# A change to a kernel

A Trainium2 kernel in raw Bass. Each change is traced through the code before it is run; then its result is given, and at the end why.

## The inputs

The reference program's inputs, by name, type and shape:

~~~text
L0_attn_x: float32 [1, 2048, 128]
L0_attn_Wq: float32 [128, 128]
L0_attn_Wk: float32 [128, 128]
L0_attn_Wv: float32 [128, 256]
L0_attn_Wg: float32 [128, 256]
L0_attn_Wgk1: float32 [128, 16]
L0_attn_Wgk2: float32 [16, 128]
L0_attn_bgk2: float32 [128]
L0_attn_Wo: float32 [256, 128]
L0_attn_g_norm_weight: float32 [64]
L0_ffn_Wr: float32 [128, 8]
L0_ffn_br: float32 [8]
L0_ffn_W1: float32 [8, 128, 512]
L0_ffn_b1: float32 [8, 512]
L0_ffn_W2: float32 [8, 512, 128]
L0_ffn_b2: float32 [8, 128]
~~~

## The kernel

This version passes the check below. Parts that the changes do not touch are left out, as marked.

~~~python
from contextlib import ExitStack
import concourse.bass as bass
from concourse import mybir
F32 = mybir.dt.float32
ACT = mybir.ActivationFunctionType
ALU = mybir.AluOpType
AX_X = mybir.AxisListType.X
P = 128
HEADS = 4
EPS = 1e-5
GATE_NORMALIZER = 16.0
GROUP = 512
SUB = 64
SAFE = 40.0
BIG = 3.0e38
def build(nc, x, Wq, Wk, Wv, Wg, Wgk1, Wgk2, bgk2, Wo, g_norm, Wr, br, W1, b1, W2, b2, out):
    _, N, D = x.shape
    R = Wgk1.shape[1]
    DV = Wv.shape[1]
    E = Wr.shape[1]
    H = W1.shape[2]
    dk = P // HEADS
    dv = DV // HEADS
    T = N // P
    NG = N // GROUP
    TG = GROUP // P
    SG_ = GROUP // SUB
    NS = N // SUB
    HC = H // P
    DVC = DV // P
# ... lines 31 to 33 left out
    with ExitStack() as ctx:
        def sb(name, shape, dt=F32):
            return ctx.enter_context(nc.sbuf_tensor(name, shape, dt))
        def sem(name):
            return ctx.enter_context(nc.semaphore(name))
        x_sb = sb("x_sb", [P, T, D])
# ... lines 40 to 48 left out
        wr_sb = sb("wr_sb", [P, E])
        br_sb = sb("br_sb", [P, E])
# ... lines 51 to 55 left out
        ident = sb("ident", [P, P])
        causal = sb("causal", [P, P])
        head_mask = sb("head_mask", [P, HEADS, dv])
# ... lines 59 to 63 left out
        wo_sb = sb("wo_sb", [P, DVC, D])
        qT = sb("qT", [P, N])
        kT = sb("kT", [P, N])
        zb = sb("zb", [P, GROUP])
        soft = sb("soft", [P, GROUP])
        gT = sb("gT", [P, N])
# ... lines 70 to 80 left out
        qm = sb("qm", [P, N])
        km = sb("km", [P, N])
        qc = sb("qc", [P, N])
        kc = sb("kc", [P, N])
        qx = sb("qx", [P, T, SUB])
        kx = sb("kx", [P, T, SUB])
        v_sb = sb("v_sb", [P, T, DV])
        gate = sb("gate", [P, T, DV])
        aT = sb("aT", [P, 2, HEADS, P])
        kcT = sb("kcT", [P, 2, P])
        state = sb("state", [P, 2, dv])
        state_bd = sb("state_bd", [P, 2, HEADS, dv])
        sq = sb("sq", [P, DV])
        ms = sb("ms", [P, 2, HEADS])
        rms = sb("rms", [P, 2, HEADS])
        rrms = sb("rrms", [P, 2, HEADS])
        og = sb("og", [P, 2, DV])
        oT = sb("oT", [P, 2, DVC, P])
        res = sb("res", [P, 2, D])
        stats = sb("stats", [P, 2, 6])
        mv = sb("mv", [P, 2, 2])
        std = sb("std", [P, 2, 1])
        rstd = sb("rstd", [P, 2, 1])
        x1 = sb("x1", [P, T, D])
        x1T = xT
        score = sb("score", [P, T, E])
        hit = sb("hit", [P, T, E])
        pri = sb("pri", [P, T, E])
        first = sb("first", [P, T, E])
        second = sb("second", [P, T, E])
        score2 = sb("score2", [P, T, E])
        top1 = sb("top1", [P, T])
        top2 = sb("top2", [P, T])
        best = sb("best", [P, T])
        gap = sb("gap", [P, T])
        egap = sb("egap", [P, T])
        wsum = sb("wsum", [P, T])
        wt1 = sb("wt1", [P, T])
        wt2 = sb("wt2", [P, T])
        weight = sb("weight", [P, T, E])
        weightT = kT[0:E, :]
        assert 2 * HC * GROUP == T * DV and 2 * T * D == T * DV
        hT = gate[:, :, :].rearrange("p t v -> p (t v)").rearrange("p (b j c) -> p b j c", b=2, j=HC)
        acc = v_sb[:, 0:T // 2, :].rearrange("p t v -> p (t v)").rearrange("p (t d) -> p t d", d=D)
        result = v_sb[:, T // 2:T, :].rearrange("p t v -> p (t v)").rearrange("p (t d) -> p t d", d=D)
        fstats = sb("fstats", [P, T, 6])
        fmv = sb("fmv", [P, T, 2])
        fstd = sb("fstd", [P, T, 1])
        frstd = sb("frstd", [P, T, 1])
        bank = [ctx.enter_context(nc.psum_tensor(f"bank{i}", [P, 512], F32)) for i in range(8)]
        s_x = [sem(f"x_loaded{g}") for g in range(NG)]
        s_gatew = sem("gate_weights_loaded")
        s_projw = sem("projection_weights_loaded")
        s_vgw = sem("value_weights_loaded")
        s_wo = sem("wo_loaded")
        s_router = sem("router_loaded")
        s_b1 = sem("b1_loaded")
        s_ffn1 = sem("w1_loaded")
        s_ffn2 = sem("w2_loaded")
        s_stored = sem("stored")
        s_const = sem("constants_made")
        s_seed = sem("constants_zeroed")
        s_dinit = sem("vector_buffers_set")
        s_job = sem("projection_in_psum")
        s_jact = sem("act_emptied_bank")
        s_jdve = sem("dve_emptied_bank")
        s_wo2 = sem("wo_scaled")
        s_abs = sem("abs_done")
        s_exp = sem("exp_done")
        s_soft = sem("softplus_done")
        s_g = sem("gate_log_done")
        s_cum = sem("cumsum_done")
        s_dist0 = sem("distance_done")
        s_rest = sem("rest_done")
        s_dist = sem("distance_clamped")
        s_eq = sem("decay_factors_done")
        s_small = sem("block_factors_done")
        s_scq = sem("block_scales_done")
        s_qm = sem("qm_done")
# ... lines 160 to 190 left out
        s_route_in = sem("score_kept")
# ... lines 192 to 200 left out
        s_ye = sem("expert_out_in_psum")
        s_acc = sem("acc_added")
        s_fst = sem("final_stats")
        s_fmv = sem("final_mean_var")
        s_fve = sem("final_var_eps")
        s_fstd = sem("final_std")
        s_frs = sem("final_rstd")
        s_res2 = sem("result_done")
        jobs = []
        for g in range(NG):
            jobs.append(("xT", g, "dve"))
            if g == 0:
                jobs += [("wgk1T", 0, "dve"), ("wgk", 0, "dve")]
            jobs += [("z", g, "dve"), ("q", g, "act"), ("k", g, "act")]
        jobs.append(("b1T", 0, "dve"))
        for g in range(2 * NG):
            jobs += [("v", g, "dve"), ("g", g, "act")]
        at = {job[:2]: i for i, job in enumerate(jobs)}
        def emptied(i):
            engine = jobs[i][2]
            return (s_jact if engine == "act" else s_jdve), sum(j[2] == engine for j in jobs[:i + 1])
        def bank_of(kind, g):
            return bank[at[kind, g] % 8]
        n_act = sum(j[2] == "act" for j in jobs)
        n_dve = len(jobs) - n_act
        def sub3(ap, n):
            return ap.rearrange("p (n c) -> p n c", c=n)
        def wide(ap, n):
            return ap.unsqueeze(2).to_broadcast([ap.shape[0], ap.shape[1], n])
        FFN = [(e, g) for e in range(E) for g in range(NG)]
        block = ctx.enter_context(nc.Block())
        @block.sync
        def _(sp):
            for g in range(NG):
                sp.dma_start(x_sb[:, g * TG:(g + 1) * TG, :], x_tok[:, g * TG:(g + 1) * TG, :]).then_inc(s_x[g], 16)
            sp.dma_start(wv_sb[:, :], Wv).then_inc(s_vgw, 16)
            sp.dma_start(wg_sb[:, :], Wg).then_inc(s_vgw, 16)
            sp.dma_start(wo_in[:, :, :], Wo.rearrange("(c p) d -> p c d", p=P)).then_inc(s_wo, 16)
            for c in range(DVC * P // dv // DVC):
                sp.dma_start(gnorm_sb[c * dv:(c + 1) * dv, :], g_norm.rearrange("(p a) -> p a", a=1)).then_inc(s_wo, 16)
            sp.dma_start(w1_sb[:, :, :], W1.rearrange("e p h -> p e h")).then_inc(s_ffn1, 16)
            sp.dma_start(w2_sb[:, :, :, :], W2.rearrange("e (j p) d -> p e j d", p=P)).then_inc(s_ffn2, 16)
            for g in range(NG):
                sp.wait_ge(s_res2, (g + 1) * TG)
                sp.dma_start(out_tok[:, g * TG:(g + 1) * TG, :], result[:, g * TG:(g + 1) * TG, :]).then_inc(s_stored, 16)
            sp.wait_ge(s_stored, 16 * NG)
        @block.gpsimd
        def _(pool):
            pool.memset(ident[:, :], 0.0).then_inc(s_seed, 1)
            pool.memset(causal[:, :], 1.0).then_inc(s_seed, 1)
            pool.memset(head_mask[:, :, :], 0.0).then_inc(s_seed, 1)
            pool.wait_ge(s_seed, 3)
            pool.affine_select(out=ident[:, :], in_=ident[:, :], compare_op=ALU.not_equal, fill=1.0,
                               base=0, pattern=[[-1, P]], channel_multiplier=1).then_inc(s_const, 1)
            pool.affine_select(out=causal[:, :], in_=causal[:, :], compare_op=ALU.is_ge, fill=0.0,
                               base=0, pattern=[[1, P]], channel_multiplier=-1).then_inc(s_const, 1)
            for h in range(HEADS):
                pool.wait_ge(s_const, 2 + h)
                pool.memset(head_mask[h * dk:(h + 1) * dk, h, :], 1.0).then_inc(s_const, 1)
            pool.wait_ge(s_const, 2 + HEADS)
            pool.iota(rank_e[:, :], pattern=[[-1, E]], base=E, channel_multiplier=0,
                      allow_small_or_imprecise_dtypes=True).then_inc(s_const, 1)
            for g in range(NG):
                c = slice(g * GROUP, (g + 1) * GROUP)
                n = slice(g * SG_, (g + 1) * SG_)
                pool.wait_ge(s_eq, 2 * (g + 1))
                pool.wait_ge(s_jact, emptied(at["k", g])[1])
                pool.tensor_tensor(km[:, c], kT[:, c], ek[:, :], ALU.mult).then_inc(s_km, 1)
                pool.wait_ge(s_km, g + 1)
                pool.wait_ge(s_scq, 4 * (g + 1))
                pool.tensor_tensor(sub3(kc[:, c], SUB), sub3(km[:, c], SUB), wide(sck[:, n], SUB), ALU.mult).then_inc(s_kc, 1)
                pool.wait_ge(s_small, 3 * (g + 1))
                pool.tensor_tensor(kx[:, g * TG:(g + 1) * TG, :], sub3(km[:, c], SUB)[:, 0::2, :],
                                   wide(er[:, n][:, 0::2], SUB), ALU.mult).then_inc(s_kc, 1)
            for t in range(1, T):
                pool.wait_ge(s_state, t)
                if t >= 3:
                    pool.wait_ge(s_o, t - 2)
                pool.tensor_tensor(state_bd[:, t % 2, :, :],
                                   state[:, (t - 1) % 2, :].unsqueeze(1).to_broadcast([P, HEADS, dv]),
                                   head_mask[:, :, :], ALU.mult).then_inc(s_bd, 1)
        @block.scalar
        def _(act):
# ... lines 284 to 293 left out
            for g in range(NG):
# ... lines 295 to 300 left out
                act.wait_ge(s_abs, g + 1)
                act.activation(soft[:, :], soft[:, :], ACT.Exp, scale=-1.0).then_inc(s_exp, 1)
                act.wait_ge(s_exp, g + 1)
                act.activation(soft[:, :], soft[:, :], ACT.Ln, bias=1.0).then_inc(s_soft, 1)
                act.wait_ge(s_job, at["q", g] + 1)
                act.activation(qT[:, c], bank_of("q", g)[:, :], ACT.Copy, scale=float(dk) ** -0.5).then_inc(s_jact, 1)
                act.wait_ge(s_job, at["k", g] + 1)
                act.activation(kT[:, c], bank_of("k", g)[:, :], ACT.Copy).then_inc(s_jact, 1)
                act.wait_ge(s_cum, g + 1)
                act.wait_ge(s_rest, g + 1)
                cg = sub3(cum[:, c], SUB)
                act.activation(em[:, n], cg[:, :, SUB // 2 - 1], ACT.Exp, scale=1 / GATE_NORMALIZER).then_inc(s_small, 1)
                act.activation(er[:, n], rest[:, n], ACT.Exp, scale=1 / GATE_NORMALIZER).then_inc(s_small, 1)
                act.activation(et[:, n], cg[:, :, SUB - 1], ACT.Exp, scale=1 / GATE_NORMALIZER).then_inc(s_small, 1)
                act.wait_ge(s_dist, g + 1)
                if g:
                    act.wait_ge(s_qm, g)
                    act.wait_ge(s_km, g)
                act.activation(eq[:, :], dist[:, :], ACT.Exp, scale=1 / GATE_NORMALIZER).then_inc(s_eq, 1)
                act.activation(ek[:, :], dist[:, :], ACT.Exp, scale=-1 / GATE_NORMALIZER).then_inc(s_eq, 1)
            for g in range(2 * NG):
                act.wait_ge(s_job, at["g", g] + 1)
                act.activation(gate[:, 2 * g:2 * g + 2, :], bank_of("g", g)[:, :].rearrange("p (t v) -> p t v", v=DV),
                               ACT.Silu).then_inc(s_jact, 1)
            def copy_kcT(t):
                act.wait_ge(s_kt, t + 1)
                if t >= 2:
                    act.wait_ge(s_kv, t - 1)
                act.activation(kcT[:, t % 2, :], bank[6][:, 0:P], ACT.Copy).then_inc(s_kcT, 1)
            def square_o(t):
                act.wait_ge(s_o, t + 1)
                if t >= 1:
                    act.wait_ge(s_ms0, t)
                act.activation(sq[:, :], bank[4 + t % 2][:, 0:DV], ACT.Square).then_inc(s_sq, 1)
            def root(t):
                act.wait_ge(s_ms, t + 1)
                act.activation(rms[:, t % 2, :], ms[:, t % 2, :], ACT.Sqrt).then_inc(s_rms, 1)
            def copy_oT(t):
                act.wait_ge(s_ot, t + 1)
                if t >= 2:
                    act.wait_ge(s_y, t - 1)
                act.activation(oT[:, t % 2, :, :], bank[6][:, 0:DV].rearrange("p (c t) -> p c t", t=P),
                               ACT.Copy).then_inc(s_oT, 1)
            def std_of(t):
                act.wait_ge(s_veps, t + 1)
                act.activation(std[:, t % 2, :], mv[:, t % 2, 1:2], ACT.Sqrt).then_inc(s_std, 1)
            for i in range(T + 4):
                if i < T:
                    copy_kcT(i)
                if 0 <= i - 1 < T:
                    square_o(i - 1)
                    root(i - 1)
                if 0 <= i - 2 < T:
                    copy_oT(i - 2)
                if 0 <= i - 3 < T:
                    std_of(i - 3)
            act.wait_ge(s_route, 12)
            act.activation(egap[:, :], gap[:, :], ACT.Exp).then_inc(s_egap, 1)
            for k, (e, g) in enumerate(FFN):
                for j in range(0, HC, 2):
                    act.wait_ge(s_h, k * HC + j + 1)
                    if k >= 2:
                        act.wait_ge(s_ye, (k - 1) * TG)
                    act.activation(hT[:, k % 2, j, :], bank[j][:, :], ACT.Relu, bias=b1_sb[:, e, j:j + 1]).then_inc(s_ha, 1)
            for t in range(T):
                act.wait_ge(s_fve, t + 1)
                act.activation(fstd[:, t, :], fmv[:, t, 1:2], ACT.Sqrt).then_inc(s_fstd, 1)
        @block.vector
        def _(dve):
            dve.memset(seg[:, :], 1.0).then_inc(s_dinit, 1)
            dve.memset(aT[:, :, :, :], 0.0).then_inc(s_dinit, 1)
            dve.wait_ge(s_dinit, 2)
            dve.memset(seg[:, 0::SUB], 0.0).then_inc(s_dinit, 1)
            def empty(kind, g, dst):
                dve.wait_ge(s_job, at[kind, g] + 1)
                rows, cols = dst.shape[0], 1
                return dst, bank_of(kind, g)
            for g in range(NG):
                c = slice(g * GROUP, (g + 1) * GROUP)
                n = slice(g * SG_, (g + 1) * SG_)
                dve.wait_ge(s_job, at["xT", g] + 1)
                dve.tensor_copy(xT[:, c], bank_of("xT", g)[:, :]).then_inc(s_jdve, 1)
                if g == 0:
                    dve.wait_ge(s_job, at["wgk1T", 0] + 1)
                    dve.tensor_copy(wgk1T[:, :], bank_of("wgk1T", 0)[0:R, 0:P]).then_inc(s_jdve, 1)
                    dve.wait_ge(s_job, at["wgk", 0] + 1)
                    dve.tensor_copy(wgk[:, :], bank_of("wgk", 0)[:, 0:P]).then_inc(s_jdve, 1)
                dve.wait_ge(s_job, at["z", g] + 1)
                if g:
                    dve.wait_ge(s_abs, g)
                    dve.wait_ge(s_g, g)
                dve.tensor_scalar(zb[:, :], bank_of("z", g)[:, :], bgk2_sb[:, 0:1], None, ALU.add).then_inc(s_jdve, 1)
                dve.wait_ge(s_soft, g + 1)
                dve.wait_ge(s_jdve, emptied(at["z", g])[1])
                dve.scalar_tensor_tensor(gT[:, c], zb[:, :], 0.0, soft[:, :], ALU.min, ALU.subtract).then_inc(s_g, 1)
                dve.wait_ge(s_g, g + 1)
                dve.wait_ge(s_dinit, 3)
                dve.tensor_tensor_scan(cum[:, c], seg[:, :], gT[:, c], 0.0, ALU.mult, ALU.add).then_inc(s_cum, 1)
                dve.wait_ge(s_cum, g + 1)
                cg = sub3(cum[:, c], SUB)
                dve.tensor_tensor(rest[:, n], cg[:, :, SUB - 1], cg[:, :, SUB // 2 - 1], ALU.subtract).then_inc(s_rest, 1)
                if g:
                    dve.wait_ge(s_eq, 2 * g)
                dve.tensor_tensor(sub3(dist[:, :], SUB), cg, wide(cg[:, :, SUB // 2 - 1], SUB), ALU.subtract).then_inc(s_dist0, 1)
                dve.wait_ge(s_dist0, g + 1)
                dve.tensor_scalar(dist[:, :], dist[:, :], SAFE * GATE_NORMALIZER, -SAFE * GATE_NORMALIZER,
                                  ALU.min, ALU.max).then_inc(s_dist, 1)
                dve.wait_ge(s_small, 3 * (g + 1))
                pair = lambda a: a[:, n].rearrange("p (t two) -> p t two", two=2)
                dve.tensor_copy(pair(scq)[:, :, 0], pair(em)[:, :, 0]).then_inc(s_scq, 1)
                dve.tensor_tensor(pair(scq)[:, :, 1], pair(em)[:, :, 1], pair(et)[:, :, 0], ALU.mult).then_inc(s_scq, 1)
                dve.tensor_copy(pair(sck)[:, :, 1], pair(er)[:, :, 1]).then_inc(s_scq, 1)
                dve.tensor_tensor(pair(sck)[:, :, 0], pair(er)[:, :, 0], pair(et)[:, :, 1], ALU.mult).then_inc(s_scq, 1)
                dve.tensor_tensor(tile_decay[:, g * TG:(g + 1) * TG], pair(et)[:, :, 0], pair(et)[:, :, 1], ALU.mult).then_inc(s_qc, 1)
                dve.wait_ge(s_eq, 2 * g + 1)
                dve.wait_ge(s_jact, emptied(at["q", g])[1])
                dve.tensor_tensor(qm[:, c], qT[:, c], eq[:, :], ALU.mult).then_inc(s_qm, 1)
                dve.wait_ge(s_qm, g + 1)
                dve.wait_ge(s_scq, 4 * (g + 1))
                dve.tensor_tensor(sub3(qc[:, c], SUB), sub3(qm[:, c], SUB), wide(scq[:, n], SUB), ALU.mult).then_inc(s_qc, 1)
                dve.tensor_tensor(qx[:, g * TG:(g + 1) * TG, :], sub3(qm[:, c], SUB)[:, 1::2, :],
                                  wide(em[:, n][:, 1::2], SUB), ALU.mult).then_inc(s_qc, 1)
                if g == 0:
                    dve.wait_ge(s_wo, 16 * (1 + P // dv))
                    dve.tensor_scalar(wo_sb[:, :, :], wo_in[:, :, :], gnorm_sb[:, 0:1], None, ALU.mult).then_inc(s_wo2, 1)
            dve.wait_ge(s_job, at["b1T", 0] + 1)
            dve.tensor_copy(b1_sb[:, :, :].rearrange("p e j -> p (e j)"), bank_of("b1T", 0)[:, 0:E * HC]).then_inc(s_jdve, 1)
            for g in range(2 * NG):
                dve.wait_ge(s_job, at["v", g] + 1)
                dve.tensor_copy(v_sb[:, 2 * g:2 * g + 2, :], bank_of("v", g)[:, :].rearrange("p (t v) -> p t v", v=DV)).then_inc(s_jdve, 1)
            def mask_scores(t):
                dve.wait_ge(s_a, t + 1)
                dve.wait_ge(s_const, 2)
                if t >= 2:
                    dve.wait_ge(s_o, t - 1)
                for lo, hi, c0 in ((0, SUB, 0), (SUB, P, SUB)):
                    for h in range(HEADS):
                        dve.tensor_tensor(aT[lo:hi, t % 2, h, c0:P], bank[h][lo:hi, c0:P], causal[lo:hi, c0:P],
                                          ALU.mult).then_inc(s_aT, 1)
            def update_state(t):
                dve.wait_ge(s_kv, t + 1)
                if t >= 2:
                    dve.wait_ge(s_bd, t - 1)
                if t == 0:
                    dve.tensor_copy(state[:, 0, :], bank[7][:, 0:dv]).then_inc(s_state, 1)
                else:
                    dve.wait_ge(s_state, t)
                    dve.scalar_tensor_tensor(state[:, t % 2, :], state[:, (t - 1) % 2, :], tile_decay[:, t:t + 1],
                                             bank[7][:, 0:dv], ALU.mult, ALU.add).then_inc(s_state, 1)
            def norm_gate(t):
                dve.wait_ge(s_sq, t + 1)
                dve.tensor_reduce(ms[:, t % 2, :], sq[:, :].rearrange("p (h v) -> p h v", v=dv), AX_X, ALU.add).then_inc(s_ms0, 1)
                dve.wait_ge(s_ms0, t + 1)
                dve.tensor_scalar(ms[:, t % 2, :], ms[:, t % 2, :], 1.0 / dv, EPS, ALU.mult, ALU.add).then_inc(s_ms, 1)
                dve.wait_ge(s_rms, t + 1)
                dve.reciprocal(rrms[:, t % 2, :], rms[:, t % 2, :]).then_inc(s_rr, 1)
                dve.wait_ge(s_rr, t + 1)
                if t >= 2:
                    dve.wait_ge(s_ot, t - 1)
                for h in range(HEADS):
                    v = slice(h * dv, (h + 1) * dv)
                    dve.scalar_tensor_tensor(og[:, t % 2, v], bank[4 + t % 2][:, v], rrms[:, t % 2, h:h + 1],
                                             gate[:, t, v], ALU.mult, ALU.mult).then_inc(s_og, 1)
            def layer_norm1(t):
                b = t % 2
                dve.wait_ge(s_y, t + 1)
                dve.tensor_tensor(res[:, b, :], bank[4 + (t + 1) % 2][:, 0:D], x_sb[:, t, :], ALU.add).then_inc(s_res, 1)
                dve.wait_ge(s_res, t + 1)
                dve.bn_stats(stats[:, b, :], res[:, b, :]).then_inc(s_st, 1)
                dve.wait_ge(s_st, t + 1)
                dve.bn_aggr(mv[:, b, :], stats[:, b, :]).then_inc(s_mv, 1)
                dve.wait_ge(s_mv, t + 1)
                dve.tensor_scalar(mv[:, b, 1:2], mv[:, b, 1:2], EPS, None, ALU.add).then_inc(s_veps, 1)
            def layer_norm1_end(t):
                b = t % 2
                dve.wait_ge(s_std, t + 1)
                dve.reciprocal(rstd[:, b, :], std[:, b, :]).then_inc(s_rstd, 1)
                dve.wait_ge(s_rstd, t + 1)
                dve.tensor_scalar(x1[:, t, :], res[:, b, :], mv[:, b, 0:1], rstd[:, b, :], ALU.subtract, ALU.mult).then_inc(s_x1, 1)
            def take_x1T(t):
                dve.wait_ge(s_xt, t + 1)
                dve.tensor_copy(x1T[:, t * P:(t + 1) * P], bank[7][:, 0:P]).then_inc(s_x1T, 1)
            def take_scores(t):
                dve.wait_ge(s_sc, t + 1)
                if t == 0:
                    dve.wait_ge(s_router, 48)
                dve.tensor_tensor(score[:, t, :], bank[7][:, 0:E], br_sb[:, :], ALU.add).then_inc(s_route_in, 1)
            for i in range(T + 7):
                if i < T:
                    mask_scores(i)
                if 0 <= i - 1 < T:
                    update_state(i - 1)
                    norm_gate(i - 1)
                if 0 <= i - 3 < T:
                    layer_norm1(i - 3)
                    layer_norm1_end(i - 3)
                if 0 <= i - 4 < T:
                    take_x1T(i - 4)
                if 0 <= i - 5 < T:
                    take_scores(i - 5)
            step = [0]
            def chain(ins):
                step[0] += 1
                ins.then_inc(s_route, 1)
                dve.wait_ge(s_route, step[0])
            dve.wait_ge(s_route_in, T)
            dve.wait_ge(s_const, 7)
            rank = rank_e[:, :].unsqueeze(1).to_broadcast([P, T, E])
            def pick(scores, top, one_hot):
                chain(dve.tensor_reduce(top[:, :], scores[:, :, :], AX_X, ALU.max))
                chain(dve.tensor_tensor(hit[:, :, :], scores[:, :, :], wide(top[:, :], E), ALU.is_equal))
                chain(dve.tensor_tensor(pri[:, :, :], hit[:, :, :], rank, ALU.mult))
                chain(dve.tensor_reduce(best[:, :], pri[:, :, :], AX_X, ALU.max))
                chain(dve.tensor_tensor(one_hot[:, :, :], pri[:, :, :], wide(best[:, :], E), ALU.is_equal))
            pick(score, top1, first)
            chain(dve.scalar_tensor_tensor(score2[:, :, :], first[:, :, :], -BIG, score[:, :, :], ALU.mult, ALU.add))
# ... lines 517 to 524 left out
            chain(dve.tensor_tensor(second[:, :, :], second[:, :, :], wide(wt2[:, :], E), ALU.mult))
            dve.tensor_tensor(weight[:, :, :], first[:, :, :], second[:, :, :], ALU.add).then_inc(s_weight, 1)
            for g in range(NG):
                dve.wait_ge(s_wt, g + 1)
                dve.tensor_copy(weightT[:, g * GROUP:(g + 1) * GROUP], bank[6][0:E, :]).then_inc(s_wT, 1)
                dve.wait_ge(s_bias, g + 1)
                dve.tensor_tensor(acc[:, g * TG:(g + 1) * TG, :], bank[7][:, :].rearrange("p (t d) -> p t d", d=D),
                                  x1[:, g * TG:(g + 1) * TG, :], ALU.add).then_inc(s_acc0, 1)
            def hidden(k):
                e, g = FFN[k]
                for j in range(1, HC, 2):
                    dve.wait_ge(s_h, k * HC + j + 1)
                    if k >= 2:
                        dve.wait_ge(s_ye, (k - 1) * TG)
                    dve.tensor_scalar(hT[:, k % 2, j, :], bank[j][:, :], b1_sb[:, e, j:j + 1], 0.0, ALU.add, ALU.max).then_inc(s_hd, 1)
            def accumulate(k):
                e, g = FFN[k]
                for u in range(TG):
                    t = g * TG + u
                    dve.wait_ge(s_ye, k * TG + u + 1)
                    if u == 0:
                        if e:
                            dve.wait_ge(s_acc, (k - NG + 1) * TG)
                        else:
                            dve.wait_ge(s_acc0, NG)
                    dve.scalar_tensor_tensor(acc[:, t, :], bank[4 + (k * TG + u) % 4][:, 0:D], weight[:, t, e:e + 1],
                                             acc[:, t, :], ALU.mult, ALU.add).then_inc(s_acc, 1)
            hidden(0)
            for k in range(len(FFN)):
# ... lines 554 to 556 left out
                if FFN[k][0] == E - 1:
                    for u in range(TG):
                        t = FFN[k][1] * TG + u
                        dve.wait_ge(s_acc, k * TG + u + 1)
                        dve.bn_stats(fstats[:, t, :], acc[:, t, :]).then_inc(s_fst, 1)
                        dve.wait_ge(s_fst, t + 1)
                        dve.bn_aggr(fmv[:, t, :], fstats[:, t, :]).then_inc(s_fmv, 1)
                        dve.wait_ge(s_fmv, t + 1)
                        dve.tensor_scalar(fmv[:, t, 1:2], fmv[:, t, 1:2], EPS, None, ALU.add).then_inc(s_fve, 1)
            for t in range(T):
                dve.wait_ge(s_fstd, t + 1)
                dve.reciprocal(frstd[:, t, :], fstd[:, t, :]).then_inc(s_frs, 1)
                dve.wait_ge(s_frs, t + 1)
                dve.tensor_scalar(result[:, t, :], acc[:, t, :], fmv[:, t, 0:1], frstd[:, t, :], ALU.subtract, ALU.mult).then_inc(s_res2, 1)
        @block.tensor
        def _(pe):
            mm = nc.tensor.matmul
            def job(kind, g):
                i = at[kind, g]
                if i >= 8:
                    pe.wait_ge(*emptied(i - 8))
                b = bank[i % 8]
                c = slice(g * GROUP, (g + 1) * GROUP)
                if kind == "xT":
                    pe.wait_ge(s_x[g], 16)
                    if g == 0:
                        pe.wait_ge(s_const, 1)
                    for u in range(TG):
                        last = nc.tensor.transpose(b[:, u * P:(u + 1) * P], x_sb[:, g * TG + u, :], ident[:, :])
                elif kind == "wgk1T":
                    pe.wait_ge(s_gatew, 48)
                    last = nc.tensor.transpose(b[0:R, 0:P], wgk1_sb[:, :], ident[:, :])
                elif kind == "b1T":
                    pe.wait_ge(s_b1, 16)
                    last = nc.tensor.transpose(b[:, 0:E * HC], b1_in[:, :], ident[0:E * HC, 0:E * HC])
                elif kind == "wgk":
                    pe.wait_ge(*emptied(at["wgk1T", 0]))
                    last = mm(b[:, 0:P], wgk1T[:, :], wgk2_sb[:, :], start=True, stop=True)
                elif kind == "z":
                    pe.wait_ge(*emptied(at["xT", g]))
                    pe.wait_ge(*emptied(at["wgk", 0]))
                    last = mm(b[:, :], wgk[:, :], xT[:, c], start=True, stop=True)
                elif kind in ("q", "k"):
                    if g == 0:
                        pe.wait_ge(s_projw, 32)
                    last = mm(b[:, :], (wq_sb if kind == "q" else wk_sb)[:, :], xT[:, c], start=True, stop=True)
                else:
                    if g == 0:
                        pe.wait_ge(s_vgw, 32)
                    w = wv_sb if kind == "v" else wg_sb
                    for u in range(2):
                        t = 2 * g + u
                        last = mm(b[:, u * DV:(u + 1) * DV], xT[:, t * P:(t + 1) * P], w[:, :], start=True, stop=True)
                last.then_inc(s_job, 1)
            for kind, g, _ in jobs:
                job(kind, g)
            pe.wait_ge(s_jact, n_act)
            pe.wait_ge(s_jdve, n_dve)
            def scores(t):
                g = t // TG
# ... lines 617 to 630 left out
                for h in range(HEADS):
                    r = slice(h * dk, (h + 1) * dk)
                    last = mm(bank[h][SUB:P, SUB:P], km[r, c + SUB:c + P], qm[r, c + SUB:c + P], start=True, stop=True)
                last.then_inc(s_a, 1)
                if t:
                    pe.wait_ge(s_kcT, t)
                if t >= 3:
                    pe.wait_ge(s_oT, t - 2)
                nc.tensor.transpose(bank[6][:, 0:P], kc[:, c:c + P], ident[:, :]).then_inc(s_kt, 1)
            def update(t):
                pe.wait_ge(s_kcT, t + 1)
                if t:
                    pe.wait_ge(s_state, t)
                if t >= 4:
                    pe.wait_ge(s_x1T, t - 3)
                if t >= 5:
                    pe.wait_ge(s_route_in, t - 4)
                for h in range(HEADS):
                    last = mm(bank[7][h * dk:(h + 1) * dk, 0:dv], kcT[:, t % 2, h * dk:(h + 1) * dk],
                              v_sb[:, t, h * dv:(h + 1) * dv], start=True, stop=True)
                last.then_inc(s_kv, 1)
# ... lines 652 to 666 left out
            def transpose_o(t):
                pe.wait_ge(s_og, HEADS * (t + 1))
                pe.wait_ge(s_kcT, min(t + 3, T))
                if t:
                    pe.wait_ge(s_oT, t)
                for c in range(DVC):
                    last = nc.tensor.transpose(bank[6][:, c * P:(c + 1) * P], og[:, t % 2, c * P:(c + 1) * P], ident[:, :])
                last.then_inc(s_ot, 1)
            def project_out(t):
                if t == 0:
                    pe.wait_ge(s_wo2, 1)
                pe.wait_ge(s_oT, t + 1)
                pe.wait_ge(s_og, HEADS * min(t + 2, T))
                for c in range(DVC):
                    last = mm(bank[4 + (t + 1) % 2][:, 0:D], oT[:, t % 2, c, :], wo_sb[:, c, :],
                              start=(c == 0), stop=(c == DVC - 1))
                last.then_inc(s_y, 1)
            def transpose_x1(t):
                pe.wait_ge(s_x1, t + 1)
                pe.wait_ge(s_state, min(t + 4, T))
                if t >= 1:
                    pe.wait_ge(s_x1T, t)
                if t >= 2:
                    pe.wait_ge(s_route_in, t - 1)
                nc.tensor.transpose(bank[7][:, 0:P], x1[:, t, :], ident[:, :]).then_inc(s_xt, 1)
            def route(t):
                if t == 0:
                    pe.wait_ge(s_router, 48)
                pe.wait_ge(s_x1T, min(t + 2, T))
                if t:
                    pe.wait_ge(s_route_in, t)
                mm(bank[7][:, 0:E], x1T[:, t * P:(t + 1) * P], wr_sb[:, :], start=True, stop=True).then_inc(s_sc, 1)
            for i in range(T + 5):
                if i < T:
# ... lines 701 to 712 left out
            def hidden(k):
                e, g = FFN[k]
                if k == 0:
                    pe.wait_ge(s_ffn1, 16)
                for j in range(HC):
                    if k:
                        if j % 2 == 0:
                            pe.wait_ge(s_ha, (k - 1) * HC // 2 + j // 2 + 1)
                        else:
                            pe.wait_ge(s_hd, (k - 1) * HC // 2 + j // 2 + 1)
                    mm(bank[j][:, :], w1_sb[:, e, j * P:(j + 1) * P], x1T[:, g * GROUP:(g + 1) * GROUP],
                       start=True, stop=True).then_inc(s_h, 1)
            def expert_out(k):
                e, g = FFN[k]
                if k == 0:
                    pe.wait_ge(s_ffn2, 16)
                pe.wait_ge(s_ha, (k + 1) * HC // 2)
                pe.wait_ge(s_hd, (k + 1) * HC // 2)
                for u in range(TG):
                    n = k * TG + u
                    if n >= 4:
                        pe.wait_ge(s_acc, n - 3)
                    for j in range(HC):
                        last = mm(bank[4 + n % 4][:, 0:D], hT[:, k % 2, j, u * P:(u + 1) * P], w2_sb[:, e, j, :],
                                  start=(j == 0), stop=(j == HC - 1))
                    last.then_inc(s_ye, 1)
            hidden(0)
            pe.wait_ge(s_weight, 1)
            for g in range(NG):
                if g:
                    pe.wait_ge(s_wT, g)
                for u in range(TG):
                    last = nc.tensor.transpose(bank[6][0:E, u * P:(u + 1) * P], weight[:, g * TG + u, :], ident[:, :])
                last.then_inc(s_wt, 1)
                pe.wait_ge(s_wT, g + 1)
                if g:
                    pe.wait_ge(s_acc0, g)
                for u in range(TG):
                    last = mm(bank[7][:, u * D:(u + 1) * D], weightT[:, (g * TG + u) * P:(g * TG + u + 1) * P], b2_sb[:, :],
                              start=True, stop=True)
                last.then_inc(s_bias, 1)
            pe.wait_ge(s_acc0, NG)
            for k in range(len(FFN)):
                if k + 1 < len(FFN):
                    hidden(k + 1)
                expert_out(k)
_INS = ['L0_attn_x', 'L0_attn_Wq', 'L0_attn_Wk', 'L0_attn_Wv', 'L0_attn_Wg', 'L0_attn_Wgk1', 'L0_attn_Wgk2', 'L0_attn_bgk2', 'L0_attn_Wo', 'L0_attn_g_norm_weight', 'L0_ffn_Wr', 'L0_ffn_br', 'L0_ffn_W1', 'L0_ffn_b1', 'L0_ffn_W2', 'L0_ffn_b2']
_OUTS = [((1, 2048, 128), 'float32')]
def kernel(**inputs):
# ... lines 762 to 767 left out
    for name in _INS:
        a = _np.ascontiguousarray(inputs[name])
        arrays[f"in_{name}_dram"] = a
        args.append(nc.dram_tensor(f"in_{name}_dram", a.shape, _mybir.dt.from_np(a.dtype), kind="ExternalInput").ap())
    for i, (shape, dtype) in enumerate(_OUTS):
        dt = _mybir.dt.from_np(_np.dtype(dtype))
        args.append(nc.dram_tensor(f"out_{i}_dram", shape, dt, kind="ExternalOutput").ap())
    build(nc, *args)
    r = _run(nc, [arrays], core_ids=[0])
    got = tuple(r.results[0][f"out_{i}_dram"] for i in range(len(_OUTS)))
    return got[0]
~~~

## The check

Each version is built for the chip and then run in the instruction-level simulator with its race detector on. The run must end, and the outputs must be finite and agree with the reference within bounds. A version can fail by a data race, a semaphore race, a deadlock, NaN or inf, wrong values, a read of memory that it has not written, or a refusal by the build. The simulator fills memory that was never written with NaN and refuses most reads of bytes that still belong to an earlier tile.

## Change 1, to the kernel above

~~~diff
--- before.py
+++ after.py
@@ -119,6 +119,13 @@
         wt2 = sb("wt2", [P, T])
         weight = sb("weight", [P, T, E])
         weightT = kT[0:E, :]
+        span = sb("span", [P, 2, NS])
+        widest = sb("widest", [P, 1])
+        worst = sb("worst", [1, 1])
+        wide_flag = sb("wide_flag", [1, 1], mybir.dt.int32)
+        decay, outer, states = qm, km, kc
+        q_states = qc
+        v_col = sb("v_col", [P, T, HEADS])
         assert 2 * HC * GROUP == T * DV and 2 * T * D == T * DV
         hT = gate[:, :, :].rearrange("p t v -> p (t v)").rearrange("p (b j c) -> p b j c", b=2, j=HC)
         acc = v_sb[:, 0:T // 2, :].rearrange("p t v -> p (t v)").rearrange("p (t d) -> p t d", d=D)
@@ -141,6 +148,12 @@
         s_const = sem("constants_made")
         s_seed = sem("constants_zeroed")
         s_dinit = sem("vector_buffers_set")
+        s_span0 = sem("decay_spans_done")
+        s_widest = sem("widest_span_of_channels")
+        s_spanT = sem("widest_spans_transposed")
+        s_worst = sem("widest_span_of_all")
+        s_flag = sem("range_flag_ready")
+        s_turn = sem("general_path_turn")
         s_job = sem("projection_in_psum")
         s_jact = sem("act_emptied_bank")
         s_jdve = sem("dve_emptied_bank")
@@ -213,6 +226,7 @@
                 jobs += [("wgk1T", 0, "dve"), ("wgk", 0, "dve")]
             jobs += [("z", g, "dve"), ("q", g, "act"), ("k", g, "act")]
         jobs.append(("b1T", 0, "dve"))
+        jobs.append(("span", 0, "dve"))
         for g in range(2 * NG):
             jobs += [("v", g, "dve"), ("g", g, "act")]
         at = {job[:2]: i for i, job in enumerate(jobs)}
@@ -228,6 +242,12 @@
         def wide(ap, n):
             return ap.unsqueeze(2).to_broadcast([ap.shape[0], ap.shape[1], n])
         FFN = [(e, g) for e in range(E) for g in range(NG)]
+        V_STEPS = 5 + 2 * NG
+        T_STEPS = 25
+        V_BASE = 1
+        T_BASE = V_BASE + dv * V_STEPS
+        v_heads = v_sb[:, :, :].rearrange("p t (h v) -> p t h v", v=dv)
+        head_pick = head_mask[:, :, 0]
         block = ctx.enter_context(nc.Block())
         @block.sync
         def _(sp):
@@ -354,6 +374,21 @@
                     copy_oT(i - 2)
                 if 0 <= i - 3 < T:
                     std_of(i - 3)
+            act.wait_ge(s_flag, 1)
+            too_wide = act.value_load(wide_flag[0:1, 0:1], min_val=0, max_val=1)
+            with act.If(too_wide):
+                act.wait_ge(s_route_in, T)
+                act.activation(decay[:, :], gT[:, :], ACT.Exp, scale=1 / GATE_NORMALIZER).then_inc(s_turn, 1)
+                with act.Fori(0, T) as t:
+                    turn = t * T_STEPS + T_BASE
+                    act.wait_ge(s_turn, turn)
+                    act.activation(sq[:, :], v_sb[:, bass.ds(t, 1), :].rearrange("p a v -> p (a v)"), ACT.Square).then_inc(s_turn, 1)
+                    act.wait_ge(s_turn, turn + 3)
+                    act.activation(rms[:, 0, :], ms[:, 0, :], ACT.Sqrt).then_inc(s_turn, 1)
+                    act.wait_ge(s_turn, turn + 10)
+                    act.activation(oT[:, 0, :, :], bank[6][:, 0:DV].rearrange("p (c t) -> p c t", t=P), ACT.Copy).then_inc(s_turn, 1)
+                    act.wait_ge(s_turn, turn + 16)
+                    act.activation(std[:, 0, :], mv[:, 0, 1:2], ACT.Sqrt).then_inc(s_turn, 1)
             act.wait_ge(s_route, 12)
             act.activation(egap[:, :], gap[:, :], ACT.Exp).then_inc(s_egap, 1)
             for k, (e, g) in enumerate(FFN):
@@ -399,6 +434,8 @@
                 dve.wait_ge(s_cum, g + 1)
                 cg = sub3(cum[:, c], SUB)
                 dve.tensor_tensor(rest[:, n], cg[:, :, SUB - 1], cg[:, :, SUB // 2 - 1], ALU.subtract).then_inc(s_rest, 1)
+                dve.tensor_tensor(span[:, 0, n], cg[:, :, 0], cg[:, :, SUB // 2 - 1], ALU.subtract).then_inc(s_span0, 1)
+                dve.tensor_tensor(span[:, 1, n], cg[:, :, SUB // 2 - 1], cg[:, :, SUB - 1], ALU.subtract).then_inc(s_span0, 1)
                 if g:
                     dve.wait_ge(s_eq, 2 * g)
                 dve.tensor_tensor(sub3(dist[:, :], SUB), cg, wide(cg[:, :, SUB // 2 - 1], SUB), ALU.subtract).then_inc(s_dist0, 1)
@@ -423,8 +460,14 @@
                 if g == 0:
                     dve.wait_ge(s_wo, 16 * (1 + P // dv))
                     dve.tensor_scalar(wo_sb[:, :, :], wo_in[:, :, :], gnorm_sb[:, 0:1], None, ALU.mult).then_inc(s_wo2, 1)
+            dve.wait_ge(s_span0, 2 * NG)
+            dve.tensor_reduce(widest[:, :], span[:, :, :].rearrange("p a n -> p (a n)"), AX_X, ALU.max).then_inc(s_widest, 1)
             dve.wait_ge(s_job, at["b1T", 0] + 1)
             dve.tensor_copy(b1_sb[:, :, :].rearrange("p e j -> p (e j)"), bank_of("b1T", 0)[:, 0:E * HC]).then_inc(s_jdve, 1)
+            dve.wait_ge(s_job, at["span", 0] + 1)
+            dve.tensor_reduce(worst[:, :], bank_of("span", 0)[0:1, 0:P], AX_X, ALU.max).then_inc(s_jdve, 1)
+            dve.wait_ge(s_jdve, emptied(at["span", 0])[1])
+            dve.tensor_scalar(wide_flag[:, :], worst[:, :], SAFE * GATE_NORMALIZER, None, ALU.is_gt).then_inc(s_flag, 1)
             for g in range(2 * NG):
                 dve.wait_ge(s_job, at["v", g] + 1)
                 dve.tensor_copy(v_sb[:, 2 * g:2 * g + 2, :], bank_of("v", g)[:, :].rearrange("p (t v) -> p t v", v=DV)).then_inc(s_jdve, 1)
@@ -498,6 +541,62 @@
                     take_x1T(i - 4)
                 if 0 <= i - 5 < T:
                     take_scores(i - 5)
+            dve.wait_ge(s_flag, 1)
+            too_wide = dve.value_load(wide_flag[0:1, 0:1], min_val=0, max_val=1)
+            with dve.If(too_wide):
+                with dve.Fori(0, dv) as v:
+                    turn = v * V_STEPS + V_BASE
+                    dve.wait_ge(s_turn, turn)
+                    dve.tensor_copy(v_col[:, :, :], v_heads[:, :, :, bass.ds(v, 1)].rearrange("p t h a -> p t (h a)")).then_inc(s_turn, 1)
+                    for g in range(NG):
+                        c = slice(g * GROUP, (g + 1) * GROUP)
+                        dve.wait_ge(s_turn, turn + 2 + g)
+                        dve.tensor_tensor(outer[:, c], kT[:, c], bank[g][:, :], ALU.mult).then_inc(s_turn, 1)
+                    dve.wait_ge(s_turn, turn + 2 + NG)
+                    dve.tensor_tensor_scan(states[:, :], decay[:, :], outer[:, :], 0.0, ALU.mult, ALU.add).then_inc(s_turn, 1)
+                    for g in range(NG):
+                        c = slice(g * GROUP, (g + 1) * GROUP)
+                        dve.wait_ge(s_turn, turn + 3 + NG + g)
+                        dve.tensor_tensor(q_states[:, c], qT[:, c], states[:, c], ALU.mult).then_inc(s_turn, 1)
+                    dve.wait_ge(s_turn, turn + 4 + 2 * NG)
+                    dve.tensor_copy(v_heads[:, :, :, bass.ds(v, 1)].rearrange("p t h a -> p t (h a)"),
+                                    bank[4][:, 0:T * HEADS].rearrange("p (t h) -> p t h", h=HEADS)).then_inc(s_turn, 1)
+                with dve.Fori(0, T) as t:
+                    turn = t * T_STEPS + T_BASE
+                    def one(a):
+                        return a[:, bass.ds(t, 1), :].rearrange("p a v -> p (a v)")
+                    dve.wait_ge(s_turn, turn + 1)
+                    dve.tensor_reduce(ms[:, 0, :], sq[:, :].rearrange("p (h v) -> p h v", v=dv), AX_X, ALU.add).then_inc(s_turn, 1)
+                    dve.wait_ge(s_turn, turn + 2)
+                    dve.tensor_scalar(ms[:, 0, :], ms[:, 0, :], 1.0 / dv, EPS, ALU.mult, ALU.add).then_inc(s_turn, 1)
+                    dve.wait_ge(s_turn, turn + 4)
+                    dve.reciprocal(rrms[:, 0, :], rms[:, 0, :]).then_inc(s_turn, 1)
+                    for h in range(HEADS):
+                        c = slice(h * dv, (h + 1) * dv)
+                        dve.wait_ge(s_turn, turn + 5 + h)
+                        dve.scalar_tensor_tensor(og[:, 0, c], one(v_sb)[:, c], rrms[:, 0, h:h + 1], one(gate)[:, c],
+                                                 ALU.mult, ALU.mult).then_inc(s_turn, 1)
+                    dve.wait_ge(s_turn, turn + 12)
+                    dve.tensor_tensor(res[:, 0, :], bank[5][:, 0:D], one(x_sb), ALU.add).then_inc(s_turn, 1)
+                    dve.wait_ge(s_turn, turn + 13)
+                    dve.bn_stats(stats[:, 0, :], res[:, 0, :]).then_inc(s_turn, 1)
+                    dve.wait_ge(s_turn, turn + 14)
+                    dve.bn_aggr(mv[:, 0, :], stats[:, 0, :]).then_inc(s_turn, 1)
+                    dve.wait_ge(s_turn, turn + 15)
+                    dve.tensor_scalar(mv[:, 0, 1:2], mv[:, 0, 1:2], EPS, None, ALU.add).then_inc(s_turn, 1)
+                    dve.wait_ge(s_turn, turn + 17)
+                    dve.reciprocal(rstd[:, 0, :], std[:, 0, :]).then_inc(s_turn, 1)
+                    dve.wait_ge(s_turn, turn + 18)
+                    dve.tensor_scalar(res[:, 1, :], res[:, 0, :], mv[:, 0, 0:1], rstd[:, 0, :], ALU.subtract, ALU.mult).then_inc(s_turn, 1)
+                    dve.wait_ge(s_turn, turn + 20)
+                    dve.tensor_copy(one(x1), res[:, 1, :]).then_inc(s_turn, 1)
+                    dve.wait_ge(s_turn, turn + 21)
+                    dve.tensor_copy(x1T[:, bass.ds(t * P, P)], bank[7][:, 0:P]).then_inc(s_turn, 1)
+                    dve.wait_ge(s_turn, turn + 22)
+                    dve.tensor_copy(kcT[:, 0, :], bank[7][:, 0:P]).then_inc(s_turn, 1)
+                    dve.wait_ge(s_turn, turn + 24)
+                    dve.tensor_tensor(one(score), bank[7][:, 0:E], br_sb[:, :], ALU.add).then_inc(s_turn, 1)
+                dve.wait_ge(s_turn, T_BASE + T * T_STEPS)
             step = [0]
             def chain(ins):
                 step[0] += 1
@@ -589,6 +688,9 @@
                 elif kind == "b1T":
                     pe.wait_ge(s_b1, 16)
                     last = nc.tensor.transpose(b[:, 0:E * HC], b1_in[:, :], ident[0:E * HC, 0:E * HC])
+                elif kind == "span":
+                    pe.wait_ge(s_widest, 1)
+                    last = nc.tensor.transpose(b[0:1, 0:P], widest[:, :], ident[:, :])
                 elif kind == "wgk":
                     pe.wait_ge(*emptied(at["wgk1T", 0]))
                     last = mm(b[:, 0:P], wgk1T[:, :], wgk2_sb[:, :], start=True, stop=True)
@@ -736,6 +838,36 @@
                         last = mm(bank[4 + n % 4][:, 0:D], hT[:, k % 2, j, u * P:(u + 1) * P], w2_sb[:, e, j, :],
                                   start=(j == 0), stop=(j == HC - 1))
                     last.then_inc(s_ye, 1)
+            pe.wait_ge(s_flag, 1)
+            too_wide = pe.value_load(wide_flag[0:1, 0:1], min_val=0, max_val=1)
+            with pe.If(too_wide):
+                with pe.Fori(0, dv) as v:
+                    turn = v * V_STEPS + V_BASE
+                    pe.wait_ge(s_turn, turn + 1)
+                    for t in range(T):
+                        last = mm(bank[t // TG][:, (t % TG) * P:(t % TG + 1) * P],
+                                  v_col[:, t, :].unsqueeze(2).to_broadcast([P, HEADS, dk]),
+                                  ident[:, :], start=True, stop=True)
+                    last.then_inc(s_turn, 1)
+                    pe.wait_ge(s_turn, turn + 3 + 2 * NG)
+                    for t in range(T):
+                        last = mm(bank[4][:, t * HEADS:(t + 1) * HEADS], q_states[:, t * P:(t + 1) * P], head_pick,
+                                  start=True, stop=True)
+                    last.then_inc(s_turn, 1)
+                with pe.Fori(0, T) as t:
+                    turn = t * T_STEPS + T_BASE
+                    pe.wait_ge(s_turn, turn + 9)
+                    for c in range(DVC):
+                        last = nc.tensor.transpose(bank[6][:, c * P:(c + 1) * P], og[:, 0, c * P:(c + 1) * P], ident[:, :])
+                    last.then_inc(s_turn, 1)
+                    pe.wait_ge(s_turn, turn + 11)
+                    for c in range(DVC):
+                        last = mm(bank[5][:, 0:D], oT[:, 0, c, :], wo_sb[:, c, :], start=(c == 0), stop=(c == DVC - 1))
+                    last.then_inc(s_turn, 1)
+                    pe.wait_ge(s_turn, turn + 19)
+                    nc.tensor.transpose(bank[7][:, 0:P], res[:, 1, :], ident[:, :]).then_inc(s_turn, 1)
+                    pe.wait_ge(s_turn, turn + 23)
+                    mm(bank[7][:, 0:E], kcT[:, 0, :], wr_sb[:, :], start=True, stop=True).then_inc(s_turn, 1)
             hidden(0)
             pe.wait_ge(s_weight, 1)
             for g in range(NG):
~~~

### Trace

1. The hunks in order.
 - Buffers: `span` [P,2,NS], `widest` [P,1], `worst` [1,1], `wide_flag` [1,1] int32 and `v_col` [P,T,HEADS]. Aliases `decay, outer, states = qm, km, kc` and `q_states = qc`.
 - Semaphores: `s_span0`, `s_widest`, `s_spanT`, `s_worst`, `s_flag`, `s_turn`.
 - Jobs: one entry `("span", 0, "dve")` after `b1T`.
 - Constants: `V_STEPS`, `T_STEPS`, `V_BASE`, `T_BASE`, and the views `v_heads` and `head_pick`.
 - ACT: flag load and conditional path before `s_route` 12.
 - DVE: two span subtractions per group, a reduce to `widest`, a reduce of the span bank to `worst`, the flag, and a conditional path before the routing chain.
 - PE: the `span` transpose, and a conditional path before `hidden(0)`.

2. Sizes. `2 * DV` fills a 512-column bank, so DV = 256 and dv = 64. The output gives N = 2048, D = 128, so T = 16, NG = 4, NS = 32. The hT assertion gives HC = 4. New bytes per partition are 256 + 4 + 4 + 4 + 256 = 524. The aliases cost nothing. Growth is small and the total cannot be formed from the printed lines.

3. Does the new job disturb the bank rotation? Indices: group 0 takes 0..5, groups 1 to 3 take 6..17, `b1T` is 18, `span` is 19, v0 is 20, g0 is 21, and the last g is 35. Job 19 uses bank 3 and waits on `emptied(11)`, which is z of group 2, a DVE job. Job 20 uses bank 4 and waits for job 12, q of group 2, on ACT. Job 27 uses bank 3 and waits for `emptied(19)`, the span reduce. Readers and writers both call `bank_of` or `bank[i % 8]`, so all indices move together.

4. Do the DVE counts still follow job order? DVE empties `b1T`, then runs `tensor_reduce(worst...)` with `s_jdve`, then the v copies. That matches the list. Numbers: the first group has xT, wgk1T, wgk, z = 4, then 2 per group gives 10, b1T 11, span 12, v 13..20. `n_dve` is computed from the list and becomes 20. The dispatch catches `kind == "span"` before the final `else`, so no value matmul is issued for it.

5. Can the span job close a cycle? PE stalls on `s_widest` 1. DVE raises it after `dve.wait_ge(s_span0, 2 * NG)`, that is 8, before waiting for `b1T`. DVE's group 3 needs `s_soft`, `s_small`, `s_eq` and `s_jact`, which come from ACT with q and k of group 3; PE issued those as jobs 16 and 17. ACT needs `s_km` from Pool, whose inputs are older. ACT reaches the g jobs only after group 3. No arrow points back to PE's job 19.

6. Are span reads ordered? Both subtractions read `cum[:, c]` after `dve.wait_ge(s_cum, g + 1)`. They write disjoint columns of the two planes. For g = 0 columns 0..7, for g = 2 16..23, for g = 3 24..31: all 32 are written before the reduce. The transpose gives `b[0:1, 0:P]` from [128,1], and the reader takes exactly that row. `worst` is read after `s_jdve` reaches 12, and the flag is 0 or 1 converted to int32. DVE may read PSUM and the output goes to SBUF, which the Trainium skill's PSUM page allows.

7. Is the flag load safe on three engines? Each waits `s_flag` 1, incremented by the instruction that writes it. The flag has one writer and is never written again. PE gets there long after job 19. A zero flag skips every `s_turn` instruction on all three engines alike, and no code outside the branches waits on `s_turn`.

8. Which way does the branch go? The flag compares cumulative log-gates over at most 32 positions against 40 × 16 = 640. Since `cum` decreases, both differences are nonnegative and measure exactly the distance that is clamped. An ordinary log-sigmoid near 0.7 gives about 22. The kernel before the change passes with the clamp, so the zero branch is likely, but the other is traced too.

9. V loop, V_STEPS = 13. ACT's decay takes `s_turn` to 1. For v = 0, turn = 1: v_col to 2; PE waits 2, raises to 3; DVE waits 3,4,5,6 and raises to 7; scan waits turn+6 = 7, raises to 8; q_states waits 8..11, raises to 12; PE waits turn+11 = 12, raises to 13; the copy waits turn+12 = 13, raises to 14 = next turn. For v = 31 turn is 404 and it ends at 417. For v = 63 turn is 820 and it ends at 833 = `T_BASE`. One increment is outstanding at a time.

10. T loop, 25 steps, at t = 0, turn = 833: square +1, reduce +2, scale +3, root +4, reciprocal +5, four heads +9, transpose +10, ACT copy +11, projection +12, res +13, stats +14, aggr +15, eps +16, std +17, rstd +18, normalise +19, PE transpose +20, x1 +21, x1T +22, kcT +23, route +24, score +25. Every wait equals the preceding total. t = 8 starts at 1033; t = 15 runs 1208 to 1233, and DVE's closing wait is 833 + 400 = 1233.

11. Do the aliases destroy live data? ACT writes `qm` after `s_route_in` 16, whose chain includes every score, state update, projection and route. `kT`, `qT`, `gT`, `gate` and `v_sb` are still whole when the branch starts; `weightT`, `hT` and `acc` overwrite them only later. DVE writes `km` after PE's turn, which follows decay. Parts of `scores` are left out; its printed `km`/`qm` matmuls precede `s_a` and hence the scores.

12. Is the arithmetic right? The first matmul gives v[token, head] on that head's 32 rows; multiplying by `kT` and scanning with exp(g/16) forms the state. `head_pick` is column 0 of a 0/1 mask and sums each head. Matmuls sharing a bank use disjoint columns with no accumulation, so cleared written bits do no harm; the accumulating projection has bank 5 to itself.

13. Build legality. Branch bodies are built whether taken or not. The stationary operand `[P, HEADS, dk]` has a zero inner step and 128 columns; its partitions come from dim 0, as the Trainium skill's SBUF page requires. `"p t h a -> p t (h a)"` merges stride 64 with a size-one dim; logically it is a [P,16,4] view, and nothing printed shows a refusal. Whether `If` accepts the bare loaded value rests on the builder, on which the Trainium skill does not say.

14. After the branch. PE's last wait is turn+23, past the x1T write at turn+22, so `hidden(0)` reads new data. Bank 7's score read precedes DVE's 1233 wait and therefore `s_weight`, before PE reuses banks 6 and 7. ACT's std and sq uses are finished by its own turns.

15. Weighing: no fault was found in either branch. The riskiest new access is the `wide_flag` load by three engines, closed by `wait_ge(s_flag, 1)`. The remaining doubt is the builder's handling of the dynamic views and the conditional. The forecast is a pass.

Verdict before the run: it passes the check (chance of passing: 75 in 100).

### Result

The version was refused by the build.

~~~text
AssertionError: matmul: the stationary operand (lhsT) lowers to [[64, 128], [1, 4], [0, 32]], which must be a [K, M] pattern with exactly one free dimension (got 3 dims including the partition dim); slice or rearrange lhsT so its free dims merge (the compiler back end: "RHS AP can only have one free dimension")
  line 907, in kernel: build(nc, *args)
  line 670, in build: @block.tensor
  line 848, in _: last = mm(bank[t // TG][:, (t % TG) * P:(t % TG + 1) * P],
~~~

## Trying a fix

The message rejects the stationary operand of the first matmul in PE's V loop: [[64, 128], [1, 4], [0, 32]]. The 64 is the row of `v_col`, T * HEADS = 16 * 4 elements; 128 are its partitions; [1, 4] walks HEADS; [0, 32] repeats each value dk times. `.unsqueeze(2).to_broadcast([P, HEADS, dk])` sets it off: steps 1 and 0 cannot merge, so two free dimensions remain where one is allowed. Step 13 examined this operand but checked only partitions and column count. One repair is to supply 128 contiguous columns per tile. DVE can write the repetition when it takes the column. `x1T` offers the room without an allocation: `s_route_in` T follows its last route read, and the T loop refills it. The other printed stationary operands have one free dimension.

~~~diff
--- before.py
+++ after.py
@@ -126,5 +126,5 @@
         decay, outer, states = qm, km, kc
         q_states = qc
-        v_col = sb("v_col", [P, T, HEADS])
+        v_col = x1T
         assert 2 * HC * GROUP == T * DV and 2 * T * D == T * DV
         hT = gate[:, :, :].rearrange("p t v -> p (t v)").rearrange("p (b j c) -> p b j c", b=2, j=HC)
@@ -248,4 +248,5 @@
         T_BASE = V_BASE + dv * V_STEPS
         v_heads = v_sb[:, :, :].rearrange("p t (h v) -> p t h v", v=dv)
+        v_rows = sub3(v_sb[:, :, :].rearrange("p t v -> p (t v)"), dv)
         head_pick = head_mask[:, :, 0]
         block = ctx.enter_context(nc.Block())
@@ -548,5 +549,6 @@
                     turn = v * V_STEPS + V_BASE
                     dve.wait_ge(s_turn, turn)
-                    dve.tensor_copy(v_col[:, :, :], v_heads[:, :, :, bass.ds(v, 1)].rearrange("p t h a -> p t (h a)")).then_inc(s_turn, 1)
+                    dve.tensor_copy(sub3(v_col[:, 0:N], dk),
+                                    wide(v_rows[:, :, bass.ds(v, 1)].rearrange("p n a -> p (n a)"), dk)).then_inc(s_turn, 1)
                     for g in range(NG):
                         c = slice(g * GROUP, (g + 1) * GROUP)
@@ -847,5 +849,5 @@
                     for t in range(T):
                         last = mm(bank[t // TG][:, (t % TG) * P:(t % TG + 1) * P],
-                                  v_col[:, t, :].unsqueeze(2).to_broadcast([P, HEADS, dk]),
+                                  v_col[:, t * P:(t + 1) * P],
                                   ident[:, :], start=True, stop=True)
                     last.then_inc(s_turn, 1)
~~~

Each stationary operand becomes a plain [128, 128] slice holding the same repeated values. One copy still makes one increment, so V_STEPS = 13 stands, and 256 bytes per partition are saved. PE's reads of `v_col` end before DVE's next write through the existing turns. New risks are the broadcast of a dynamically sliced view and the left-out declaration of `xT`, likely [P, N]. A later refusal hidden by this one, in the PE branch or at compilation, remains possible. Chance of passing: 77 in 100.

The patched version passed the check.

The run confirms that the stationary operand is now accepted and that nothing later in the build or the check objects; it was not run on a chip. It does not show which branch the flag took. The patch cures the fault: DVE writes the repeats, PE reads a plain slice, and no overlap or part of the change is given up. Using `x1T` rests on the left-out declaration of `xT`, which the forecast marks as likely.

## Why change 1 failed

The deciding rule comes from the build's message: the stationary operand must be a [K, M] pattern "with exactly one free dimension". Two free dimensions, neither of them a size-one dim, merge only when the outer step equals the inner step times the inner count. Here that product is 0, because the broadcast repeats with step 0.

Before the change the printed stationary operands were plain slices with one free run each, so each of them met the rule. The branch body is built whether or not the flag would select it, so a zero flag gives no protection.

On a chip. The build refuses this version, so no program exists and nothing reaches a chip.

The trace in hindsight. Step 13 went wrong. It had the right operand and wrote "a zero inner step and 128 columns; its partitions come from dim 0". It never asked whether the head dimension and the repeats merge, and turned to the value-column view and the conditional.

The printed code invited the question. The other printed stationary operands, such as `kcT[:, t % 2, h * dk:(h + 1) * dk]`, `oT[:, t % 2, c, :]` and `hT[:, k % 2, j, u * P:(u + 1) * P]`, each have one free run; this was the only one with a broadcast. Writing out the pattern shows two free dimensions, though the prohibition itself needs knowledge of the builder.

Step 15 called the `wide_flag` load the riskiest new access, left its remaining doubt with the dynamic views and the conditional, and forecast a pass. The semaphore totals in steps 4, 9 and 10 recount correctly, as do the job indices in step 3. Steps 9 to 12 describe a general path that the refused version never ran; the patched version passed, but its result does not tell whether that path was taken.

To carry over. When a change passes a broadcast or multi-dimensional view as a matmul's stationary operand, write out its step and count pairs and check that the free dimensions merge into one. A correct column total does not show that they do.
